# A change to a kernel

A Trainium2 kernel in Tile. Each change is traced through the code before it is run; then its result is given, and at the end why.

## The kernel

This version passes the check below.

~~~python
import itertools
from contextlib import ExitStack
import concourse.bass as bass
import concourse.tile as tile
from concourse import mybir
from concourse.masks import make_identity
from concourse._compat import with_exitstack
F32 = mybir.dt.float32
U8 = mybir.dt.uint8
AF = mybir.ActivationFunctionType
ALU = mybir.AluOpType
AX = mybir.AxisListType
PSUM = bass.MemoryType.PSUM
P = 128
BS = 32
EPS = 1e-5
MASKED = 3.0e38
FLOOR = -1.0e38
TINY = 1.0e-30
@with_exitstack
def xattn_ffn_kernel(
    ctx: ExitStack,
    tc: tile.TileContext,
    x: bass.AP,
    ctxT: bass.AP,
    mask: bass.AP,
    pbias: bass.AP,
    lnw: bass.AP,
    wqT: bass.AP,
    wkT: bass.AP,
    wvT: bass.AP,
    woT: bass.AP,
    wgT: bass.AP,
    wuT: bass.AP,
    wdT: bass.AP,
    ag: bass.AP,
    au: bass.AP,
    ad: bass.AP,
    out: bass.AP,
):
    nc = tc.nc
    B, S, D = x.shape
    H = pbias.shape[0]
    INTER = wgT.shape[1]
    T = B * S
    DC = D // P
    GH = 4
    NG = H // GH
    GW = GH * P
    TH = T // 512
    NI = (INTER + P - 1) // P
    assert S == P and D == 512 and T == 1024
    HC = DC // 2
    HW = GW // 2
    ADD, SUB = ALU.add, ALU.subtract
    def pools(stack):
        def pool(name, bufs=1, **kw):
            return stack.enter_context(tc.tile_pool(name=name, bufs=bufs, **kw))
        return pool
    pool = pools(ctx)
    const = pool("const")
    dram = pool("dram", space=bass.MemoryType.DRAM)
    acts = pool("acts", 18, reuse_waits="tile")
    work = pool("work", 2, side="right", reuse_waits="tile")
    small = pool("small", 4, side="right", reuse_waits="tile")
    proj, rows, attn = ExitStack(), ExitStack(), ExitStack()
    toks = pools(proj)("toks", reuse_waits="tile")
    spool = pools(proj)("spool", 2, reuse_waits="tile")
    wpool = pools(proj)("wpool", 3, reuse_waits="tile")
    hpool = pools(rows)("hpool", side="right", reuse_waits="tile")
    ps_mm, ps_tp, ps = (pools(attn)(f"ps{n}", 2, space=PSUM) for n in ("mm", "tp", "at"))
    def load_w(name, src):
        t = wpool.tile([P, DC, GW], F32, tag="w", name=name)
        nc.sync.dma_start(t, src.rearrange("(c p) n -> p c n", p=P))
        return t
    def load_kv(g):
        cols = bass.ts(g, GW)
        return load_w(f"wk{g}", wkT[:, cols]), load_w(f"wv{g}", wvT[:, cols])
    def load_q(g):
        return load_w(f"wq{g}", wqT[:, bass.ts(g, GW)])
    ctx_sb = toks.tile([P, DC + 3, T], F32, tag="ctx", name="ctx_sb")
    wk0 = wpool.tile([P, DC, GW], F32, tag="w", name="wk0")
    wv0 = wpool.tile([P, DC, GW], F32, tag="w", name="wv0")
    def load_part(eng, t, src, fh, cols):
        eng.dma_start(
            t[:, bass.ts(fh, HC), cols],
            src[bass.ts(fh, D // 2), cols].rearrange("(c p) n -> p c n", p=P),
        )
    lo, hi = slice(0, HW), slice(HW, GW)
    for c in (2, 3):
        nc.scalar.dma_start(wk0[:, c, lo], wkT[bass.ts(c, P), lo])
        nc.sync.dma_start(ctx_sb[:, c, :512], ctxT[bass.ts(c, P), :512])
    load_part(nc.scalar, wk0, wkT, 0, lo)
    load_part(nc.sync, ctx_sb, ctxT, 0, slice(0, 512))
    for fh in (1, 0):
        load_part(nc.scalar, wv0, wvT, fh, lo)
        load_part(nc.sync, ctx_sb, ctxT, fh, slice(512, T))
        load_part(nc.scalar, wk0, wkT, fh, hi)
    for fh in (1, 0):
        load_part(nc.scalar, wv0, wvT, fh, hi)
    kv_w = {0: (wk0, wv0)}
    x_in = [acts.tile([P, 2, D], F32, tag="a", name=f"x_{i}") for i in range(B // 2)]
    for b in range(B):
        nc.sync.dma_start(x_in[b // 2][:, b % 2, :], x[b])
    q_w = {0: load_q(0)}
    lnw_sb = const.tile([P, DC], F32, name="lnw_sb")
    nc.gpsimd.dma_start(lnw_sb, lnw.rearrange("(c p) -> p c", p=P))
    mask_u8 = work.tile([P, B, S], U8, tag="tt", name="mask_u8")
    nc.gpsimd.dma_start(mask_u8, mask.rearrange("b q k -> q b k"))
    ident = const.tile([P, P], F32, name="ident")
    make_identity(nc, ident)
    mneg = const.tile([P, B, S], F32, name="mneg")
    nc.vector.tensor_scalar(mneg, mask_u8, 1.0, MASKED, ALU.subtract, ALU.mult)
    ag_sb = const.tile([P, NI], F32, name="ag_sb")
    au_sb = const.tile([P, NI], F32, name="au_sb")
    ad_sb = const.tile([P, D], F32, name="ad_sb")
    def rstd_of(dst, src, scale):
        nc.vector.tensor_scalar(dst, src, scale, EPS, ALU.mult, ALU.add)
        nc.scalar.activation(dst, dst, AF.Sqrt)
        nc.vector.reciprocal(dst, dst)
    def moments(mv, b, st, src):
        nc.vector.bn_stats(st, src)
        nc.vector.bn_aggr(mv[:, b, :], st)
    def transposed(y, tp):
        for c in range(DC):
            nc.tensor.transpose(tp[:, c, :], y[:, bass.ts(c, P)], ident)
        return tp
    hT = hpool.tile([P, DC + 3, T], F32, tag="hT", name="hT")
    mv1 = const.tile([P, B, 2], F32, name="mv1")
    rs1 = const.tile([P, B], F32, name="rs1")
    def norm1(b):
        st = small.tile([P, nc.vector.BN_STATS_DIM], F32, tag="st", name=f"st_{b}")
        xb = x_in[b // 2][:, b % 2, :]
        moments(mv1, b, st, xb)
        rs = rs1[:, b : b + 1]
        rstd_of(rs, mv1[:, b, 1:2], 1.0)
        y = work.tile([P, D], F32, tag="s", name=f"y_{b}", bufs=3)
        nc.vector.tensor_scalar(
            y, xb, mv1[:, b, 0:1], rs, ALU.subtract, ALU.mult
        )
        sq = work.tile([P, D], F32, tag="aT", name=f"sq_{b}")
        ss = small.tile([P, 1], F32, tag="ss", name=f"ss_{b}")
        nc.scalar.activation(sq, y, AF.Square, accum_out=ss)
        rr = small.tile([P, 1], F32, tag="rr", name=f"rr_{b}")
        rstd_of(rr, ss, 1.0 / D)
        hn = work.tile([P, D], F32, tag="pT", name=f"hn_{b}", bufs=4)
        nc.scalar.activation(hn, y, AF.Copy, scale=rr)
        return b, hn
    def norm1_T(b, hn):
        tp = transposed(hn, ps_tp.tile([P, DC, P], F32, tag="pt", name="tp"))
        nc.vector.tensor_tensor(
            hT[:, :DC, bass.ts(b, S)], tp, lnw_sb.unsqueeze(2).to_broadcast([P, DC, P]), ALU.mult
        )
    def sums_a(eng, a11, a12, a21, a22, s1, s2, s4):
        eng.tensor_tensor(s1, a21, a22, ADD)
        eng.tensor_tensor(s2, s1, a11, SUB)
        eng.tensor_tensor(a21, a11, a21, SUB)
        eng.tensor_tensor(s4, a12, s2, SUB)
        return {1: a11, 2: a12, 3: s4, 4: a22, 5: s1, 6: s2, 7: a21}
    def sums_b(eng, b11, b12, b21, b22, t1, t2, t4, eng3=None):
        eng.tensor_tensor(t1, b12, b11, SUB)
        eng.tensor_tensor(t2, b22, t1, SUB)
        (eng3 or eng).tensor_tensor(b12, b22, b12, SUB)
        eng.tensor_tensor(t4, b21, t2, SUB)
        return {1: b11, 2: b21, 3: b22, 4: t4, 5: t1, 6: t2, 7: b12}
    def combine_rows(name, w):
        a11, a12 = w[:, :HC, :HW], w[:, HC:, :HW]
        a21, a22 = w[:, :HC, HW:], w[:, HC:, HW:]
        s = spool.tile([P, 3, HC, HW], F32, tag="S", name=f"S_{name}")
        s1, s2, s4 = s[:, 0], s[:, 1], s[:, 2]
        return sums_a(nc.gpsimd, a11, a12, a21, a22, s1, s2, s4)
    def combine_tokens(src):
        b11, b12 = src[:, :HC, :512], src[:, :HC, 512:]
        b21, b22 = src[:, HC:DC, :512], src[:, HC:DC, 512:]
        t1, t2, t4 = (
            src[:, DC + i, :].rearrange("p (c n) -> p c n", c=HC) for i in range(3)
        )
        return sums_b(nc.vector, b11, b12, b21, b22, t1, t2, t4, nc.gpsimd)
    def seven(name, tiles, product, part, pool, tag="mm"):
        def bank(i):
            return [
                pool.tile([P, 512], F32, tag=tag, name=f"mm_{name}_{i}_{t}") for t in tiles
            ]
        m = bank(2)
        for t in tiles:
            product(2, t, m[t], True)
            nc.scalar.copy(part(1, 1, t), m[t])
            yield
        m = bank(1)
        for t in tiles:
            product(1, t, m[t], True)
            nc.vector.tensor_tensor(part(1, 1, t), part(1, 1, t), m[t], ADD)
            yield
        for i, r, c in ((6, 1, 2), (7, 2, 2), (4, 2, 1)):
            for t in tiles:
                product(i, t, m[t], False)
                nc.scalar.copy(part(r, c, t), m[t])
                yield
        m = bank(5)
        for i, r, c in ((5, 2, 2), (3, 1, 2)):
            for t in tiles:
                product(i, t, m[t], i == 5)
                nc.vector.tensor_tensor(part(r, c, t), part(r, c, t), m[t], ADD)
                yield
    def project_T(name, w, src, heads):
        for j in range(GH):
            heads.append(acts.tile([P, T], F32, tag="a", name=f"{name}_{j}"))
        def product(i, t, out, first):
            for c in range(HC):
                nc.tensor.matmul(
                    out, w[i][:, c, bass.ts(t, P)], src[i][:, c, :],
                    start=(first and c == 0), stop=(c == HC - 1), skip_group_check=True,
                )
        def part(r, c, t):
            return heads[2 * (r - 1) + t][:, bass.ts(c - 1, 512)]
        yield from seven(name, range(2), product, part, ps_mm)
    def project_V(name, w, src, pairs, *banks):
        for i in range(B // 2):
            pairs.append(acts.tile([P, 2, GW], F32, tag="a", name=f"{name}_{i}"))
        def product(i, t, out, first):
            for k in range(2):
                for c in range(HC):
                    nc.tensor.matmul(
                        out[:, bass.ts(k, HW)],
                        src[i][:, c, bass.ts(2 * t + k, S)], w[i][:, c, :],
                        start=(first and k == 0 and c == 0), stop=(c == HC - 1),
                        skip_group_check=True,
                    )
        def part(r, c, t):
            return pairs[2 * (c - 1) + t][:, :, bass.ts(r - 1, HW)]
        yield from seven(name, range(2), product, part, *banks)
    def probabilities(g, b, qT, kT, pb):
        cols = bass.ts(b, S)
        n = f"{g}_{b}"
        s = work.tile([P, GH, S], F32, tag="s", name=f"s_{n}", bufs=3)
        nc.gpsimd.tensor_tensor(
            s, pb, mneg[:, b : b + 1, :].to_broadcast([P, GH, S]), ALU.add
        )
        sc = ps.tile([P, GH, S], F32, tag="sc", name=f"sc_{n}")
        for j in range(GH):
            nc.tensor.matmul(
                sc[:, j, :], qT[:, j, bass.ts(b % 2, S)], kT[j][:, cols], start=True, stop=True
            )
        nc.vector.tensor_tensor(s, sc, s, ALU.add)
        mx = small.tile([P, GH], F32, tag="mx", name=f"mx_{n}")
        nc.vector.tensor_reduce(mx, s, AX.X, ALU.max)
        nmx = small.tile([P, GH], F32, tag="nmx", name=f"nmx_{n}")
        nc.vector.tensor_scalar(nmx, mx, FLOOR, -1.0, ALU.max, ALU.mult)
        sm = small.tile([P, GH], F32, tag="sm", name=f"sm_{n}")
        for j in range(GH):
            nc.scalar.activation(
                s[:, j, :], s[:, j, :], AF.Exp,
                bias=nmx[:, j : j + 1], accum_out=sm[:, j : j + 1],
            )
        ri = small.tile([P, GH], F32, tag="ri", name=f"ri_{n}")
        nc.vector.tensor_scalar_max(ri, sm, TINY)
        nc.vector.reciprocal(ri, ri)
        nc.vector.tensor_tensor(
            s, s, ri.unsqueeze(2).to_broadcast([P, GH, S]), ALU.mult
        )
        return s
    turned = [
        dram.tile([4, BS, 4, GH * BS], F32, tag=f"turned{n}", name=f"turned_{n}")
        for n in range(4)
    ]
    turns = itertools.cycle(turned)
    def transpose_p(g, b, p):
        n = f"{g}_{b}"
        tt = work.tile([P, 4, GH, BS], F32, tag="tt", name=f"tt_{n}")
        nc.vector.transpose(tt, p.rearrange("q h (j r) -> q j h r", r=BS))
        d = next(turns)
        nc.sync.dma_start(
            d.rearrange("i c j n -> (i c) (j n)"), tt.rearrange("p j h c -> p (j h c)")
        )
        pT = work.tile([P, 4, GH, BS], F32, tag="pT", name=f"pT_{n}", bufs=4)
        for j in range(4):
            nc.sync.dma_start(
                pT[bass.ts(j, BS)].rearrange("r i h c -> r i (h c)"),
                d[:, :, j, :].rearrange("i r n -> r i n"),
            )
        return pT
    att = [
        [dram.tile([P, 2, GH, S], F32, name=f"att_{g}_{i}") for i in range(B // 2)]
        for g in range(NG)
    ]
    def attend(g, b, pT, v):
        n = f"{g}_{b}"
        av = ps.tile([P, GH, S], F32, tag="av", name=f"av_{n}")
        for j in range(GH):
            nc.tensor.matmul(
                av[:, j, :], v[b // 2][:, b % 2, bass.ts(j, P)], pT[:, :, j, :],
                start=True, stop=True,
            )
        aT = work.tile([P, GH, S], F32, tag="aT", name=f"aT_{n}")
        nc.scalar.copy(aT, av)
        nc.sync.dma_start(att[g][b // 2][:, b % 2], aT)
    pend = []
    def advance(lag):
        while len(pend) > lag:
            attend(*pend.pop(0))
    def kv(g, out):
        wk, wv = kv_w.pop(g)
        kT, v = [], []
        out[g] = kT, v
        keys = project_T(f"k{g}", combine_rows(f"k{g}", wk), ctx_t, kT)
        if g:
            yield from keys
            yield from project_V(f"v{g}", combine_rows(f"v{g}", wv), ctx_t, v, ps_mm)
        else:
            yield from itertools.islice(keys, 4)
            values = project_V(f"v{g}", combine_rows(f"v{g}", wv), ctx_t, v, ps, "sc")
            yield from itertools.islice(values, 4)
            yield from keys
            yield from values
    queries = [dram.tile([P, GH, T], F32, name=f"queries_{g}") for g in range(NG)]
    ctx_t = combine_tokens(ctx_sb)
    kvs = {}
    normed = []
    for n, _ in enumerate(kv(0, kvs)):
        if n % 2 == 1 and 5 <= n < 5 + 2 * B:
            normed.append(norm1((n - 5) // 2))
        if n % 2 == 1 and 11 <= n < 11 + 2 * B:
            norm1_T(*normed.pop(0))
    for n in normed:
        norm1_T(*n)
    h_t = combine_tokens(hT)
    res_scale = const.tile([P, B], F32, name="res_scale")
    res_bias = const.tile([P, B], F32, name="res_bias")
    nc.vector.tensor_scalar_add(res_scale, rs1, 1.0)
    nc.vector.tensor_tensor(res_bias, mv1[:, :, 0], rs1, ALU.mult)
    nc.vector.tensor_scalar_mul(res_bias, res_bias, -1.0)
    nf = INTER // P
    for t, src in ((ag_sb, ag), (au_sb, au)):
        nc.sync.dma_start(t[:, :nf], src[: nf * P].rearrange("(c p) -> p c", p=P))
        if INTER % P:
            nc.sync.dma_start(t[: INTER % P, nf : nf + 1], src[nf * P :].unsqueeze(1))
    nc.sync.dma_start(ad_sb, ad.partition_broadcast(P))
    for g in range(NG):
        if g + 1 < NG:
            q_w[g + 1] = load_q(g + 1)
        else:
            kv_w[1] = load_kv(1)
        heads = []
        for _ in project_T(f"q{g}", combine_rows(f"q{g}", q_w.pop(g)), h_t, heads):
            pass
        for j in range(GH):
            nc.sync.dma_start(queries[g][:, j, :], heads[j])
    rows.close()
    outp = ExitStack()
    wos = pools(outp)("wosA", 2, side="right", reuse_waits="tile")
    wo_t = {}
    def load_wo(g):
        src = woT[bass.ts(g, GW), :].rearrange("(c p) n -> p c n", p=P)
        if g == NG - 1:
            up, dn, t12, t4 = (
                acts.tile([P, 2, D], F32, tag="a", name=f"wo{g}_{k}") for k in range(4)
            )
            nc.sync.dma_start(up, src[:, :HC])
            nc.sync.dma_start(dn, src[:, HC:])
            t1, t2, t4 = (
                t.rearrange("p (c n) -> p c n", c=HC) for t in (t12[:, 0], t12[:, 1], t4[:, 0])
            )
        else:
            w = wos.tile([P, GH, D], F32, tag="w", name=f"wo{g}")
            nc.sync.dma_start(w, src)
            t = wos.tile([P, 3, HC, HW], F32, tag="T", name=f"T_o{g}")
            up, dn, t1, t2, t4 = w[:, :HC], w[:, HC:], t[:, 0], t[:, 1], t[:, 2]
        wo_t[g] = sums_b(
            nc.gpsimd, up[:, :, :HW], up[:, :, HW:], dn[:, :, :HW], dn[:, :, HW:], t1, t2, t4
        )
    def attended(g, i):
        a = acts.tile([P, 2, GH, S], F32, tag="a", name=f"a_{g}_{i}")
        nc.sync.dma_start(a, att[g][i])
        s = acts.tile([P, 3, HC, S], F32, tag="a", name=f"S_a{g}_{i}")
        return sums_a(
            nc.vector, a[:, 0, :HC], a[:, 0, HC:], a[:, 1, :HC], a[:, 1, HC:],
            s[:, 0], s[:, 1], s[:, 2],
        )
    def by_product(banks):
        return {n: banks[k // 2][:, k % 2, :] for k, n in enumerate((1, 2, 6, 7, 4, 5, 3))}
    def out_products(i, order, banks):
        m = by_product(banks)
        for g in order:
            sa = attended(g, i)
            for k, n in enumerate((1, 2, 6, 7, 4, 5, 3)):
                for c in range(HC):
                    nc.tensor.matmul(
                        m[n], sa[n][:, c, :], wo_t[g][n][:, c, :],
                        start=(g == order[0] and c == 0 and k % 2 == 0),
                        stop=(g == order[-1] and c == HC - 1), skip_group_check=True,
                    )
            yield
    def load_bias(g):
        pb = work.tile([P, GH, S], F32, tag="pb", name=f"pb{g}")
        nc.sync.dma_start(pb, pbias[g * GH : (g + 1) * GH].rearrange("h q k -> q h k"))
        return pb
    def load_queries(g, i):
        q = acts.tile([P, GH, 2 * S], F32, tag="a", name=f"q_{g}_{i}")
        nc.sync.dma_start(q, queries[g][:, :, bass.ts(i, 2 * S)])
        return q
    todo = [(g, i) for g in range(NG) for i in range(B // 2)]
    biases, ahead = {0: load_bias(0)}, {}
    for n in todo[:2]:
        ahead[n] = load_queries(*n)
    for g in range(NG):
        kT, v = kvs.pop(g)
        pb = biases.pop(g)
        if g + 1 < NG:
            biases[g + 1] = load_bias(g + 1)
        if g + 2 < NG:
            kv_w[g + 2] = load_kv(g + 2)
        products = kv(g + 1, kvs) if g + 1 < NG else iter(())
        if g in (1, 2):
            load_wo(g - 1)
        if g == NG - 1:
            proj.close()
            wos = pools(outp)("wosB", NG - 3, reuse_waits="tile")
            first_banks = [
                pl.tile([P, 2, HW], F32, tag=tag, name=f"m{k}_0")
                for k, (pl, tag) in enumerate(((ps_mm, "mm"), (ps_mm, "mm"), (ps_tp, "pt"), (ps_tp, "pt")))
            ]
            first_out = out_products(0, list(range(NG)), first_banks)
        for b in range(B):
            if b % 2 == 0:
                qT = ahead.pop((g, b // 2))
                at = todo.index((g, b // 2)) + 2
                if at < len(todo):
                    ahead[todo[at]] = load_queries(*todo[at])
            p = probabilities(g, b, qT, kT, pb)
            pend.append((g, b, transpose_p(g, b, p), v))
            advance(3)
            for _ in range(4 if b % 2 else 3):
                next(products, None)
            if g == NG - 1:
                if b < NG - 3:
                    load_wo(b + 2)
                if b < NG - 1:
                    next(first_out)
    load_wo(NG - 1)
    advance(0)
    next(first_out)
    attn.close()
    ps = pool("psO", 7, space=PSUM, reuse_waits="tile")
    mv2 = const.tile([P, B, 2], F32, name="mv2")
    rs2 = const.tile([P, B], F32, name="rs2")
    def residual(i, xs, m, banks):
        r1, r2 = xs[:, 0, :], xs[:, 1, :]
        u = work.tile([P, 2, HW], F32, tag="s", name=f"u_{i}", bufs=3)
        w = work.tile([P, HW], F32, tag="s", name=f"u7_{i}", bufs=3)
        nc.scalar.copy(u[:, 0], m[1])
        nc.vector.tensor_tensor(u[:, 1], u[:, 0], m[6], ADD)
        nc.vector.tensor_tensor(w, u[:, 1], m[7], ADD)
        nc.vector.tensor_tensor(r1[:, :HW], r1[:, :HW], m[2], ADD)
        nc.gpsimd.tensor_tensor(r1[:, :HW], r1[:, :HW], u[:, 0], ADD)
        nc.vector.tensor_tensor(r1[:, HW:], r1[:, HW:], m[5], ADD)
        nc.vector.tensor_tensor(r1[:, HW:], r1[:, HW:], m[3], ADD)
        nc.gpsimd.tensor_tensor(r1[:, HW:], r1[:, HW:], u[:, 1], ADD)
        nc.vector.tensor_tensor(r2, r2, banks[2][:].rearrange("p a n -> p (a n)"), ADD)
        nc.vector.tensor_tensor(
            r2.rearrange("p (a n) -> p a n", a=2), r2.rearrange("p (a n) -> p a n", a=2),
            w.unsqueeze(1).to_broadcast([P, 2, HW]), ADD,
        )
    h2 = {}
    def norm2(i, xs):
        for k in range(2):
            st = small.tile([P, nc.vector.BN_STATS_DIM], F32, tag="st", name=f"st2_{i}_{k}")
            moments(mv2, 2 * i + k, st, xs[:, k, :])
        pair = slice(2 * i, 2 * i + 2)
        rstd_of(rs2[:, pair], mv2[:, pair, 1], 1.0)
        ys = []
        for b in (2 * i, 2 * i + 1):
            y = work.tile([P, D], F32, tag="aT", name=f"y2_{b}")
            nc.vector.tensor_scalar(
                y, xs[:, b % 2, :], mv2[:, b, 0:1], rs2[:, b : b + 1], ALU.subtract, ALU.mult
            )
            ys.append((b, y))
        return ys
    def norm2_T(b, y):
        th, cols = b * S // 512, bass.ds(b * S % 512, S)
        if (0, th) not in h2:
            for f in range(2):
                h2[f, th] = acts.tile([P, HC, 512], F32, tag="a", name=f"h2_{f}_{th}")
        tp = transposed(y, ps.tile([P, DC, P], F32, tag="tp", name="tp2", bufs=1))
        nc.vector.tensor_copy(h2[0, th][:, :, cols], tp[:, :HC])
        nc.scalar.copy(h2[1, th][:, :, cols], tp[:, HC:])
    x1, ys, banks = [], [], first_banks
    for i in range(B // 2):
        last = i + 1 == B // 2
        order = [2, 3, 4, 5, 6, 7, 0, 1] if last else list(range(NG))
        if i:
            banks = [ps.tile([P, 2, HW], F32, tag="m", name=f"m{k}_{i}") for k in range(4)]
            for n, _ in enumerate(out_products(i, order, banks)):
                if n == 2:
                    for y in ys:
                        norm2_T(*y)
        m = by_product(banks)
        x1.append(acts.tile([P, 2, D], F32, tag="a", name=f"x1_{i}"))
        for k in range(2):
            b = 2 * i + k
            nc.sync.dma_start(x1[i][:, k, :], x[b])
            nc.scalar.activation(
                x1[i][:, k, :], x1[i][:, k, :], AF.Identity,
                bias=res_bias[:, b : b + 1], scale=res_scale[:, b : b + 1],
            )
        if last:
            outp.close()
        else:
            residual(i, x1[i], m, banks)
            ys = norm2(i, x1[i])
    fw = pool("fw", 4, reuse_waits="tile")
    wdp = pool("wdp", reuse_waits="tile")
    actp = pool("act", NI, reuse_waits="tile")
    NP = NI // 2
    def load_gate_up(i, eng=nc.sync):
        c0, n = i * 2 * P, min(2 * P, INTER - i * 2 * P)
        tiles = []
        for nm, src in (("wg", wgT), ("wu", wuT)):
            t = fw.tile([P, DC, 2 * P], F32, tag="w", name=f"{nm}_{i}")
            eng.dma_start(
                t[:, :, :n], src[:, c0 : c0 + n].rearrange("(c p) n -> p c n", p=P)
            )
            tiles.append(t)
        return tiles
    def load_down():
        t = wdp.tile([P, NI, D], F32, tag="wd", name="wd")
        full = INTER // P
        nc.sync.dma_start(t[:, :full, :], wdT[: full * P, :].rearrange("(c p) n -> p c n", p=P))
        if INTER % P:
            nc.sync.dma_start(t[: INTER % P, full, :], wdT[full * P :, :])
        return t
    act = [actp.tile([P, T], F32, tag="act", name=f"act_{ic}") for ic in range(NI)]
    alone = load_gate_up(NP, nc.gpsimd)
    gate_up = [load_gate_up(0, nc.gpsimd)]
    residual(i, x1[i], m, banks)
    ys = norm2(i, x1[i])
    def gated(act, gate, up, ic, m, sg):
        nc.scalar.activation(sg, gate, AF.Sigmoid, scale=ag_sb[:m, ic : ic + 1])
        nc.vector.scalar_tensor_tensor(
            sg, gate, ag_sb[:m, ic : ic + 1], sg, ALU.mult, ALU.mult
        )
        nc.vector.scalar_tensor_tensor(
            act, up, au_sb[:m, ic : ic + 1], sg, ALU.mult, ALU.mult
        )
    def last_slice(th):
        ic, m = NI - 1, INTER - (NI - 1) * P
        o = []
        for w, nm in zip(alone, ("gp", "up")):
            o.append(ps.tile([P, 512], F32, tag="m", name=f"{nm}_{th}"))
            for c in range(DC):
                nc.tensor.matmul(
                    o[-1][:m], w[:, c, :m], h2[c // HC, th][:, c % HC, :],
                    start=(c == 0), stop=(c == DC - 1),
                )
        sg = work.tile([P, 512], F32, tag="pT", name=f"sg_{th}", bufs=4)
        gated(act[ic][:m, bass.ts(th, 512)], o[0][:m], o[1][:m], ic, m, sg[:m])
    last_slice(0)
    for y in ys:
        norm2_T(*y)
    t1, t2, t3, t4 = (
        acts.tile([P, HC, 512], F32, tag="a", name=f"T{n}_h2") for n in range(1, 5)
    )
    nc.vector.tensor_tensor(t1, h2[0, 1], h2[0, 0], SUB)
    nc.gpsimd.tensor_tensor(t3, h2[1, 1], h2[0, 1], SUB)
    nc.vector.tensor_tensor(t2, h2[1, 1], t1, SUB)
    nc.vector.tensor_tensor(t4, h2[1, 0], t2, SUB)
    h2_t = {1: h2[0, 0], 2: h2[1, 0], 3: h2[1, 1], 4: t4, 5: t1, 6: t2, 7: t3}
    for i in range(NP):
        ws, gate = [], [acts.tile([P, T], F32, tag="a", name=f"gate_{i}_{r}") for r in range(2)]
        for nm, w in zip("gu", gate_up[i]):
            s = fw.tile([P, 3, HC, P], F32, tag="S", name=f"S_{nm}{i}")
            ws.append(sums_a(
                nc.gpsimd, w[:, :HC, :P], w[:, HC:, :P], w[:, :HC, P:], w[:, HC:, P:],
                s[:, 0], s[:, 1], s[:, 2],
            ))
        if i + 1 < NP:
            gate_up.append(load_gate_up(i + 1))
        if i == 0:
            wd = load_down()
        def product(n, t, out, first):
            for c in range(HC):
                nc.tensor.matmul(
                    out, ws[t][n][:, c, :], h2_t[n][:, c, :],
                    start=(first and c == 0), stop=(c == HC - 1), skip_group_check=True,
                )
        def part(r, c, t):
            return (gate[r - 1], act[2 * i + r - 1])[t][:, bass.ts(c - 1, 512)]
        for n, _ in enumerate(seven(f"f{i}", range(2), product, part, ps, "m")):
            if i == 0 and n == 3:
                last_slice(1)
        for r in range(2):
            ic = 2 * i + r
            sg = acts.tile([P, T], F32, tag="a", name=f"sg_{ic}")
            gated(act[ic], gate[r], act[ic], ic, P, sg)
    for b in range(B):
        r = work.tile([P, D], F32, tag="aT", name=f"r_{b}")
        parts = 1 if b + 1 < B else 2
        for k in range(parts):
            cols = bass.ts(k, D // parts)
            o = ps.tile([P, D // parts], F32, tag="m", name=f"dn_{b}_{k}")
            for n, ic in enumerate([NI - 1, *range(NI - 1)]):
                m = min(P, INTER - ic * P)
                nc.tensor.matmul(
                    o, act[ic][:m, bass.ts(b, S)], wd[:m, ic, cols],
                    start=(n == 0), stop=(n == NI - 1),
                )
            nc.vector.tensor_tensor(r[:, cols], o, ad_sb[:, cols], ALU.mult)
            nc.vector.tensor_tensor(r[:, cols], r[:, cols], x1[b // 2][:, b % 2, cols], ALU.add)
            nc.sync.dma_start(out[b][:, cols], r[:, cols])
_OUT = ((8, 128, 512), 'float32')
def kernel(**inputs):
    import numpy as _np
    import concourse.bacc as _bacc
    import concourse.tile as _tile
    from concourse import mybir as _mybir
    from concourse.bass_utils import run_bass_kernel_spmd as _run
    a = {k: _np.asarray(v) for k, v in inputs.items()}
    c = a["ctx_4096"]
    laid = {
        "x": a["x"],
        "ctxT": c.reshape(-1, c.shape[-1]).T,
        "mask": a["mask_BxSxS2_bk0"],
        "pbias": a["L0_xattn_position_bias"],
        "lnw": a["L0_xattn_ln_weight"],
        "wqT": a["L0_xattn_w_q"].T,
        "wkT": a["L0_xattn_w_k"].T,
        "wvT": a["L0_xattn_w_v"].T,
        "woT": a["L0_xattn_w_out"].T,
        "wgT": a["L0_ffn_Wg"].T,
        "wuT": a["L0_ffn_Wu"].T,
        "wdT": a["L0_ffn_Wd"].T,
        "ag": a["L0_ffn_ag"],
        "au": a["L0_ffn_au"],
        "ad": a["L0_ffn_ad"],
    }
    nc = _bacc.Bacc("TRN2", target_bir_lowering=False, num_devices=1)
    arrays, args = {}, []
    for name, v in laid.items():
        v = _np.ascontiguousarray(v)
        arrays[f"in_{name}_dram"] = v
        args.append(nc.dram_tensor(f"in_{name}_dram", v.shape, _mybir.dt.from_np(v.dtype), kind="ExternalInput").ap())
    args.append(nc.dram_tensor("out_0_dram", _OUT[0], _mybir.dt.from_np(_np.dtype(_OUT[1])), kind="ExternalOutput").ap())
    with _tile.TileContext(nc) as tc:
        xattn_ffn_kernel(tc, *args)
    r = _run(nc, [arrays], core_ids=[0])
    return r.results[0]["out_0_dram"]
~~~

## The check

Each version is built for the chip and then run in the instruction-level simulator with its race detector on. The run must end, and the outputs must be finite and agree with the reference within bounds. A version can fail by a data race, a semaphore race, a deadlock, NaN or inf, wrong values, a read of memory that it has not written, or a refusal by the build. The simulator fills memory that was never written with NaN and refuses most reads of bytes that still belong to an earlier tile. Tile gives a tile its slot at its first write; tiles of one tag take their slots in the order in which the code first writes them, while other ready work may be reordered; a deadlock over slots is found when the kernel is built. The race detector takes semaphore waits and drains, with what follows from them, as order. Queue order serves between TensorE's matmuls and transposes, except in the row-tile case below; on another engine it does not order a compute instruction's write after an earlier compute instruction's read, whatever the distance. It also counts as data races, when nothing orders them, two engines on one PSUM bank and 32-partition quadrant, reads included; two matmuls from different row tiles of one tiling mode into one bank and quadrant; and two Pool instructions in which different Q7 cores both read or both write the same 16 partitions, the cores being counted from each operand's start partition. A wait on an engine's compute instruction covers its earlier compute instructions. Most reads of SBUF or PSUM bytes last written under another tensor's name are refused, padding included.

## Change 1, to the kernel above

~~~diff
--- before.py
+++ after.py
@@ -61,14 +61,12 @@
     const = pool("const")
     dram = pool("dram", space=bass.MemoryType.DRAM)
     acts = pool("acts", 18, reuse_waits="tile")
-    work = pool("work", 2, side="right", reuse_waits="tile")
     small = pool("small", 4, side="right", reuse_waits="tile")
-    proj, rows, attn = ExitStack(), ExitStack(), ExitStack()
+    proj, first, attn = ExitStack(), ExitStack(), ExitStack()
     toks = pools(proj)("toks", reuse_waits="tile")
-    spool = pools(proj)("spool", 2, reuse_waits="tile")
-    wpool = pools(proj)("wpool", 3, reuse_waits="tile")
-    hpool = pools(rows)("hpool", side="right", reuse_waits="tile")
-    ps_mm, ps_tp, ps = (pools(attn)(f"ps{n}", 2, space=PSUM) for n in ("mm", "tp", "at"))
+    qw = [pools(first)(f"qw{n}", reuse_waits="tile") for n in range(2)]
+    hpool = pools(first)("hpool", side="right", reuse_waits="tile")
+    psq = pools(first)("psq", 2, space=PSUM)
     def load_w(name, src):
         t = wpool.tile([P, DC, GW], F32, tag="w", name=name)
         nc.sync.dma_start(t, src.rearrange("(c p) n -> p c n", p=P))
@@ -77,10 +75,12 @@
         cols = bass.ts(g, GW)
         return load_w(f"wk{g}", wkT[:, cols]), load_w(f"wv{g}", wvT[:, cols])
     def load_q(g):
-        return load_w(f"wq{g}", wqT[:, bass.ts(g, GW)])
+        w = qw[g % 2].tile([P, DC, GW], F32, tag="w", name=f"wq{g}")
+        nc.sync.dma_start(w, wqT[:, bass.ts(g, GW)].rearrange("(c p) n -> p c n", p=P))
+        return w
     ctx_sb = toks.tile([P, DC + 3, T], F32, tag="ctx", name="ctx_sb")
-    wk0 = wpool.tile([P, DC, GW], F32, tag="w", name="wk0")
-    wv0 = wpool.tile([P, DC, GW], F32, tag="w", name="wv0")
+    wk0 = qw[0].tile([P, DC, GW], F32, tag="w", name="wk0")
+    wv0 = qw[1].tile([P, DC, GW], F32, tag="w", name="wv0")
     def load_part(eng, t, src, fh, cols):
         eng.dma_start(
             t[:, bass.ts(fh, HC), cols],
@@ -102,10 +102,9 @@
     x_in = [acts.tile([P, 2, D], F32, tag="a", name=f"x_{i}") for i in range(B // 2)]
     for b in range(B):
         nc.sync.dma_start(x_in[b // 2][:, b % 2, :], x[b])
-    q_w = {0: load_q(0)}
     lnw_sb = const.tile([P, DC], F32, name="lnw_sb")
     nc.gpsimd.dma_start(lnw_sb, lnw.rearrange("(c p) -> p c", p=P))
-    mask_u8 = work.tile([P, B, S], U8, tag="tt", name="mask_u8")
+    mask_u8 = acts.tile([P, B, S], U8, tag="a", name="mask_u8")
     nc.gpsimd.dma_start(mask_u8, mask.rearrange("b q k -> q b k"))
     ident = const.tile([P, P], F32, name="ident")
     make_identity(nc, ident)
@@ -125,7 +124,7 @@
         for c in range(DC):
             nc.tensor.transpose(tp[:, c, :], y[:, bass.ts(c, P)], ident)
         return tp
-    hT = hpool.tile([P, DC + 3, T], F32, tag="hT", name="hT")
+    hT = hpool.tile([P, 7, 7, 256], F32, tag="hT", name="hT")
     mv1 = const.tile([P, B, 2], F32, name="mv1")
     rs1 = const.tile([P, B], F32, name="rs1")
     def norm1(b):
@@ -134,23 +133,25 @@
         moments(mv1, b, st, xb)
         rs = rs1[:, b : b + 1]
         rstd_of(rs, mv1[:, b, 1:2], 1.0)
-        y = work.tile([P, D], F32, tag="s", name=f"y_{b}", bufs=3)
+        yt = acts.tile([P, 2, D], F32, tag="a", name=f"y_{b}")
+        y, hn = yt[:, 0], yt[:, 1]
         nc.vector.tensor_scalar(
             y, xb, mv1[:, b, 0:1], rs, ALU.subtract, ALU.mult
         )
-        sq = work.tile([P, D], F32, tag="aT", name=f"sq_{b}")
         ss = small.tile([P, 1], F32, tag="ss", name=f"ss_{b}")
-        nc.scalar.activation(sq, y, AF.Square, accum_out=ss)
+        nc.scalar.activation(hn, y, AF.Square, accum_out=ss)
         rr = small.tile([P, 1], F32, tag="rr", name=f"rr_{b}")
         rstd_of(rr, ss, 1.0 / D)
-        hn = work.tile([P, D], F32, tag="pT", name=f"hn_{b}", bufs=4)
         nc.scalar.activation(hn, y, AF.Copy, scale=rr)
         return b, hn
     def norm1_T(b, hn):
-        tp = transposed(hn, ps_tp.tile([P, DC, P], F32, tag="pt", name="tp"))
-        nc.vector.tensor_tensor(
-            hT[:, :DC, bass.ts(b, S)], tp, lnw_sb.unsqueeze(2).to_broadcast([P, DC, P]), ALU.mult
-        )
+        tp = transposed(hn, psq.tile([P, DC, P], F32, tag="C", name="tp"))
+        th, tq, cols = b // 4, b // 2 % 2, bass.ts(b % 2, S)
+        for f in range(2):
+            nc.vector.tensor_tensor(
+                hT[:, 2 * f + th, tq : tq + 3 : 2, cols], tp[:, bass.ts(f, HC)],
+                lnw_sb[:, bass.ts(f, HC)].unsqueeze(2).to_broadcast([P, HC, P]), ALU.mult,
+            )
     def sums_a(eng, a11, a12, a21, a22, s1, s2, s4):
         eng.tensor_tensor(s1, a21, a22, ADD)
         eng.tensor_tensor(s2, s1, a11, SUB)
@@ -163,12 +164,12 @@
         (eng3 or eng).tensor_tensor(b12, b22, b12, SUB)
         eng.tensor_tensor(t4, b21, t2, SUB)
         return {1: b11, 2: b21, 3: b22, 4: t4, 5: t1, 6: t2, 7: b12}
-    def combine_rows(name, w):
+    def combine_rows(name, w, spool):
         a11, a12 = w[:, :HC, :HW], w[:, HC:, :HW]
         a21, a22 = w[:, :HC, HW:], w[:, HC:, HW:]
         s = spool.tile([P, 3, HC, HW], F32, tag="S", name=f"S_{name}")
         s1, s2, s4 = s[:, 0], s[:, 1], s[:, 2]
-        return sums_a(nc.gpsimd, a11, a12, a21, a22, s1, s2, s4)
+        return {"all": s, **sums_a(nc.gpsimd, a11, a12, a21, a22, s1, s2, s4)}
     def combine_tokens(src):
         b11, b12 = src[:, :HC, :512], src[:, :HC, 512:]
         b21, b22 = src[:, HC:DC, :512], src[:, HC:DC, 512:]
@@ -202,7 +203,7 @@
                 product(i, t, m[t], i == 5)
                 nc.vector.tensor_tensor(part(r, c, t), part(r, c, t), m[t], ADD)
                 yield
-    def project_T(name, w, src, heads):
+    def project_T(name, w, src, heads, *banks):
         for j in range(GH):
             heads.append(acts.tile([P, T], F32, tag="a", name=f"{name}_{j}"))
         def product(i, t, out, first):
@@ -213,7 +214,7 @@
                 )
         def part(r, c, t):
             return heads[2 * (r - 1) + t][:, bass.ts(c - 1, 512)]
-        yield from seven(name, range(2), product, part, ps_mm)
+        yield from seven(name, range(2), product, part, *banks)
     def project_V(name, w, src, pairs, *banks):
         for i in range(B // 2):
             pairs.append(acts.tile([P, 2, GW], F32, tag="a", name=f"{name}_{i}"))
@@ -229,6 +230,97 @@
         def part(r, c, t):
             return pairs[2 * (c - 1) + t][:, :, bass.ts(r - 1, HW)]
         yield from seven(name, range(2), product, part, *banks)
+    BLOCK = {1: 0, 7: 1, 2: 2, 3: 3, 5: 4, 6: 5, 4: 6}
+    def inner_tokens(v):
+        nc.vector.tensor_tensor(v[:, :, 4], v[:, :, 1], v[:, :, 0], SUB)
+        nc.vector.tensor_tensor(v[:, :, 5], v[:, :, 3], v[:, :, 4], SUB)
+        nc.vector.tensor_tensor(v[:, :, 6], v[:, :, 2], v[:, :, 5], SUB)
+    def inner_last(eng, v):
+        eng.tensor_tensor(v[:, :, 1], v[:, :, 3], v[:, :, 1], SUB)
+    def combine_tokens2():
+        def quad(n):
+            return hT[:, n, :4]
+        nc.vector.tensor_tensor(quad(4), quad(1), quad(0), SUB)
+        nc.vector.tensor_tensor(quad(5), quad(3), quad(4), SUB)
+        nc.gpsimd.tensor_tensor(quad(1), quad(3), quad(1), SUB)
+        nc.vector.tensor_tensor(quad(6), quad(2), quad(5), SUB)
+        inner_last(nc.gpsimd, hT[:, 0:3:2])
+        for v in (hT[:, 4:7], hT[:, 1:4:2]):
+            inner_tokens(v)
+            inner_last(nc.vector, v)
+    def combine_rows2(name, w, pool):
+        outer = combine_rows(name, w, pool)
+        raw = w.rearrange("p (m k) (n r c) -> p m n k r c", m=2, n=2, k=2, r=2)
+        i4 = pool.tile([P, 3, 2, 2, P], F32, tag="i4", name=f"i4_{name}")
+        i3 = pool.tile([P, 3, 3, P], F32, tag="i3", name=f"i3_{name}")
+        three = outer["all"]
+        def inner(at, s1, s2, s4):
+            return sums_a(nc.gpsimd, at(0, 0), at(1, 0), at(0, 1), at(1, 1), s1, s2, s4)
+        four = inner(lambda k, r: raw[:, :, :, k, r], *(i4[:, n] for n in range(3)))
+        rest = inner(lambda k, r: three[:, :, k, bass.ts(r, P)], *(i3[:, n] for n in range(3)))
+        def operand(i, k):
+            if i in (3, 5, 6):
+                return rest[k][:, {5: 0, 6: 1, 3: 2}[i]]
+            m, n = {1: (0, 0), 2: (1, 0), 7: (0, 1), 4: (1, 1)}[i]
+            return four[k][:, m, n]
+        return operand
+    STREAMS = {"A": (2, 1), "B": (6, 7), "C": (4, 5), "D": (3,)}
+    INNER = ((2, 1, 1), (1, 1, 1), (6, 1, 2), (7, 2, 2), (4, 2, 1), (5, 2, 2), (3, 1, 2))
+    def project_T2(name, w, dst, before):
+        kept, banks = {}, {}
+        for n, (k, r, c) in enumerate(INNER):
+            for tag, pair in STREAMS.items():
+                if k in (2, 1, 5):
+                    banks[tag] = psq.tile(
+                        [P, len(pair), 256], F32, tag=tag, name=f"mm_{name}_{tag}{k}"
+                    )
+                m = banks[tag]
+                for h, i in enumerate(pair):
+                    nc.tensor.matmul(
+                        m[:, h], w(i, k), hT[:, BLOCK[i], BLOCK[k]],
+                        start=(k in (2, 1, 5) and h == 0), stop=True, skip_group_check=True,
+                    )
+                if (tag, r) not in kept:
+                    kept[tag, r] = acts.tile(
+                        [P, 2, len(pair), 256], F32, tag="a", name=f"{name}_{tag}{r}"
+                    )
+                to = kept[tag, r][:, c - 1]
+                if k in (1, 5, 3):
+                    nc.vector.tensor_tensor(to, to, m, ADD)
+                else:
+                    nc.scalar.copy(to, m)
+            if k not in (1, 5, 3):
+                for _ in range(6):
+                    if before:
+                        before.pop(0)()
+        todo = []
+        def add(eng, a, b):
+            todo.append(lambda: eng.tensor_tensor(a, a, b, ADD))
+        def store(a, row, col, r):
+            todo.append(lambda: nc.sync.dma_start(
+                dst[:, 2 * row + r - 1, bass.ts(col, 512)].rearrange("p (q n) -> p q n", q=2), a
+            ))
+        parts = {}
+        for r in (1, 2):
+            for tag, pair in STREAMS.items():
+                for h, i in enumerate(pair):
+                    parts[i, r] = kept[tag, r][:, :, h]
+        for r in (1, 2):
+            m = {i: parts[i, r] for i in range(1, 8)}
+            add(nc.vector, m[2], m[1])
+            store(m[2], 0, 0, r)
+            add(nc.vector, m[6], m[1])
+        for r in (1, 2):
+            m = {i: parts[i, r] for i in range(1, 8)}
+            add(nc.vector, m[7], m[6])
+            add(nc.vector, m[6], m[5])
+            add(nc.gpsimd, m[5], m[7])
+            store(m[5], 1, 1, r)
+            add(nc.vector, m[4], m[7])
+            store(m[4], 1, 0, r)
+            add(nc.vector, m[6], m[3])
+            store(m[6], 0, 1, r)
+        return todo
     def probabilities(g, b, qT, kT, pb):
         cols = bass.ts(b, S)
         n = f"{g}_{b}"
@@ -302,13 +394,16 @@
         wk, wv = kv_w.pop(g)
         kT, v = [], []
         out[g] = kT, v
-        keys = project_T(f"k{g}", combine_rows(f"k{g}", wk), ctx_t, kT)
         if g:
-            yield from keys
-            yield from project_V(f"v{g}", combine_rows(f"v{g}", wv), ctx_t, v, ps_mm)
+            sk = combine_rows(f"k{g}", wk, spool)
+            yield from project_T(f"k{g}", sk, ctx_t, kT, ps_mm)
+            sv = combine_rows(f"v{g}", wv, spool)
+            yield from project_V(f"v{g}", sv, ctx_t, v, ps_mm)
         else:
+            keys = project_T(f"k{g}", combine_rows(f"k{g}", wk, qw[0]), ctx_t, kT, psq, "A")
             yield from itertools.islice(keys, 4)
-            values = project_V(f"v{g}", combine_rows(f"v{g}", wv), ctx_t, v, ps, "sc")
+            sv = combine_rows(f"v{g}", wv, qw[1])
+            values = project_V(f"v{g}", sv, ctx_t, v, psq, "B")
             yield from itertools.islice(values, 4)
             yield from keys
             yield from values
@@ -321,9 +416,14 @@
             normed.append(norm1((n - 5) // 2))
         if n % 2 == 1 and 11 <= n < 11 + 2 * B:
             norm1_T(*normed.pop(0))
+        if n == 11 + B:
+            inner_tokens(hT[:, 0:3:2])
     for n in normed:
         norm1_T(*n)
-    h_t = combine_tokens(hT)
+    combine_tokens2()
+    keys0 = dram.tile([P, GH, T], F32, name="keys0")
+    for j in range(GH):
+        nc.sync.dma_start(keys0[:, j], kvs[0][0][j])
     res_scale = const.tile([P, B], F32, name="res_scale")
     res_bias = const.tile([P, B], F32, name="res_bias")
     nc.vector.tensor_scalar_add(res_scale, rs1, 1.0)
@@ -335,17 +435,25 @@
         if INTER % P:
             nc.sync.dma_start(t[: INTER % P, nf : nf + 1], src[nf * P :].unsqueeze(1))
     nc.sync.dma_start(ad_sb, ad.partition_broadcast(P))
+    left, rows = [], combine_rows2("q0", load_q(0), qw[0])
     for g in range(NG):
+        now = rows
         if g + 1 < NG:
-            q_w[g + 1] = load_q(g + 1)
-        else:
-            kv_w[1] = load_kv(1)
-        heads = []
-        for _ in project_T(f"q{g}", combine_rows(f"q{g}", q_w.pop(g)), h_t, heads):
-            pass
-        for j in range(GH):
-            nc.sync.dma_start(queries[g][:, j, :], heads[j])
-    rows.close()
+            rows = combine_rows2(f"q{g + 1}", load_q(g + 1), qw[(g + 1) % 2])
+        left = project_T2(f"q{g}", now, queries[g], left)
+    for do in left:
+        do()
+    first.close()
+    spool = pools(proj)("spool", 2, reuse_waits="tile")
+    wpool = pools(proj)("wpool", 3, reuse_waits="tile")
+    work = pool("work", 2, side="right", reuse_waits="tile")
+    ps_mm, ps_tp, ps = (
+        pools(attn)(f"ps{n}", 2, space=PSUM, reuse_waits="tile") for n in ("mm", "tp", "at")
+    )
+    kv_w[1] = load_kv(1)
+    for j in range(GH):
+        kvs[0][0][j] = acts.tile([P, T], F32, tag="a", name=f"k0_{j}")
+        nc.sync.dma_start(kvs[0][0][j], keys0[:, j])
     outp = ExitStack()
     wos = pools(outp)("wosA", 2, side="right", reuse_waits="tile")
     wo_t = {}
~~~

### Trace

1. The hunks, in order.
 - Pools: `work` moves later. `qw` (two pools, one buffer), `hpool` and `psq` (two buffers) go on a stack named `first`; `spool`, `wpool` and the old PSUM pools open after it closes.
 - `load_q`, `wk0` and `wv0` use `qw`; `mask_u8` moves to an `acts` slot.
 - `hT` becomes `[P, 7, 7, 256]`. `norm1` keeps y and hn in one `acts` tile; `norm1_T` writes by block.
 - `combine_rows` takes a pool and also returns `"all"`; the projections take their banks.
 - New: `inner_tokens`, `inner_last`, `combine_tokens2`, `combine_rows2`, `project_T2` (two-level Winograd).
 - `kv(0)` uses `psq` tags A and B. The keys of group 0 go to DRAM `keys0` and return to `acts`. The query loop is rewritten.

2. SBUF in the first phase, bytes per partition. `acts` 18·4096 = 73728. `toks` 7·1024·4 = 28672. Each `qw`: w 8192, S 6144, i4 3·2·2·128·4 = 6144, i3 3·3·128·4 = 4608, so 25088, and 50176 for both. `hT` 49·256·4 = 50176. These make 202752. `const`: mneg 4096, ad 2048, ident 512, the remainder about 420 with 32-byte padding (INTER is not printed; NI near 11 is assumed). `small`: seven tags of 4·32 = 896. The sum is about 210720 against about 208 KiB. It fits with about 2 KiB to spare, unless the builder reserves more than the printed lines show.

3. Later space. After `first.close()` the space holds acts 72, toks 28, spool 12, wpool 24, work 26 and wosA 28 KiB: 190, plus about 8 for const and small. That fits. On the left, qw0 and qw1 lie above toks and close first; on the right, hpool lies above small. Both sides close last-in first-out, and `work` is opened before `wosA`.

4. PSUM. `psq` has tags A, B, C, D with two buffers: eight banks. Keys take two A tiles, values two B, `tp` C. After closing, mm 2, tp 2, sc 2 and av 2 again make eight, now with `reuse_waits="tile"`, since they take over bytes of `psq`.

5. Names. Could a closure meet an unset name? `work`, `spool`, `wpool` and `ps_mm` are read in `load_kv`, `probabilities` and the `g` branch of `kv`, all run after the assignment. `kv(0)` takes the else branch and uses `qw` and `psq`. The parameter `first` of each `product` merely shadows the stack. The repeated tile name `k0_0` has a precedent in `name="tp"`, though two of those can be live; the bytes are owned per tile.

6. `acts` slots before the queries. x takes 4, mask 1 until mneg is made, keys 4, values 4. `norm1` runs at n = 5, 7, 9, 11 and on to 19, and `norm1_T` from n = 11, so at most four y tiles live: 17 of 18 at worst. Square writes hn as scratch; Copy needs `rr`, which comes from that Square's `ss`, so it overwrites only afterwards.

7. `acts` slots in `project_T2`. With values 4, previous kept 8 and new kept 8, the total is 20. Does 18 deadlock? The r = 1 tiles are first written at n = 0: 4+8+4 = 16. The r = 2 tiles come at n = 3 (k = 7). By then `before` has popped six after n = 0 and six after n = 2 (k = 1 pops none). The first six are, for each r, m2+=m1, store m2, m6+=m1: the last uses of A1 and A2. The next six, r = 1: m7+=m6, m6+=m5, m5+=m7, store, m4+=m7, store: the last uses of C1. Three are free, so 16−3+4 = 17. It closes. The list has 6+16 = 22 entries and pops come after n = 0, 2, 3, 4: 24, so nothing is left over between groups.

8. Queue cycles. At g = 1 `load_q(2)` stands on the sync queue ahead of the stores of group 0, and the Pool sums for q2 stand ahead of the Pool m5+=m7. Both wait only for qw[0], released by project 0's matmuls. Those need PSUM evacuated by ScalarE and VectorE into tiles already granted. No return edge appears.

9. Token blocks. `norm1_T` writes `hT[:, 2 * f + th, tq : tq + 3 : 2, cols]`. b = 0: th 0, tq 0, inner 0 and 2. b = 3: th 0, tq 1, inner 1 and 3, columns 128–255. b = 7: th 1, tq 1. Outer 0..3 is thus b11, b12, b21, b22, agreeing with BLOCK, and likewise inside.
 `inner_tokens(hT[:, 0:3:2])` runs at n = 19, after pops at 11, 13, 15, 17 and 19, so b = 0..4 are written and token half 0 (b 0..3) is complete. kv(0) yields 28 times, so n = 19 occurs.

10. Is a raw value overwritten too early? `quad(4)` and `quad(6)` read inner 1 of blocks 0 and 2 before `inner_last(nc.gpsimd, hT[:, 0:3:2])` replaces it, and `quad(1)` is replaced after `quad(4)` read it. These are accesses of one tile on two engines, which Tile orders. Blocks 4–6 and then 1, 3 get their inner sums next, so all 49 blocks are written before the query matmuls.

11. Weights. `raw[:, :, :, k, r]` is [P, m, n, 128]; a11=(0,0), a12=at(1,0), a21=at(0,1), the same K-half and output-half roles as outside. Operands 1, 2, 7, 4 sit at (m,n) (0,0), (1,0), (0,1), (1,1); 7 is the a21 place after its in-place difference. `three` holds s1, s2, s4, hence 5→0, 6→1, 3→2. Pool operands are all SBUF and start at partition 0, so the cores keep to their own partitions.

12. Products. Each is K = 128, M = 128, N = 256. `start=(k in (2, 1, 5) and h == 0)` clears the bank; h = 1 lands on clear bits and overwrites. The Trainium skill's PSUM page states exactly that for disjoint columns. k = 6, 7, 4 add onto bank 1 and k = 3 onto bank 5. The results are c11 = m2+m1, c12 = m1+m6+m5+m3, c21 = m1+m6+m7+m4, c22 = m1+m6+m7+m5. Each kept part is copied before it is added to. An evacuation and the next matmul on that bank conflict on one tile, so Tile orders them.

13. Outer sum. m6+=m5 precedes m5+=m7, and m7 is already u3. Stores: m2 (0,0), m5 (1,1), m4 (1,0), m6 (0,1). Head 2·row+r−1 and columns 512·col + 256·q match the (n r c) split. `add` and `store` bind their arguments by call, so no late-binding fault arises.

14. Keys of group 0. Stores to `keys0` precede the reload through a DRAM tile, so the read is ordered after the write. `kvs[0][0][j]` is replaced in the list before the attention loop pops it. Slots then: values 4 + last kept 8 + 4 + two query tiles = 18, and kept tiles drain without them.

15. Weighing. The riskiest points are the 17 of 18 slots at n = 3, closed by the twelve earlier pops, and the SBUF sum in step 2, which fits narrowly on an assumed INTER. No ordering or arithmetic fault was found. Two Winograd levels in fp32 cost some rounding only. The forecast is a pass, with a refusal for space the main alternative.

Verdict before the run: it passes the check (chance of passing: 77 in 100).

### Result

The version passed the check. It also gave the right result on a Trainium2 chip.

## Why change 1 passed

A near version produced NaN or inf:

~~~text
NonfiniteError: queries_0_163 has 32768 nan elements, 25%
~~~

From that version to this one:

~~~diff
--- before.py
+++ after.py
@@ -232,9 +232,10 @@
         yield from seven(name, range(2), product, part, *banks)
     BLOCK = {1: 0, 7: 1, 2: 2, 3: 3, 5: 4, 6: 5, 4: 6}
-    def inner_tokens(eng, v):
-        eng.tensor_tensor(v[:, :, 4], v[:, :, 1], v[:, :, 0], SUB)
-        eng.tensor_tensor(v[:, :, 5], v[:, :, 3], v[:, :, 4], SUB)
+    def inner_tokens(v):
+        nc.vector.tensor_tensor(v[:, :, 4], v[:, :, 1], v[:, :, 0], SUB)
+        nc.vector.tensor_tensor(v[:, :, 5], v[:, :, 3], v[:, :, 4], SUB)
+        nc.vector.tensor_tensor(v[:, :, 6], v[:, :, 2], v[:, :, 5], SUB)
+    def inner_last(eng, v):
         eng.tensor_tensor(v[:, :, 1], v[:, :, 3], v[:, :, 1], SUB)
-        eng.tensor_tensor(v[:, :, 6], v[:, :, 2], v[:, :, 5], SUB)
     def combine_tokens2():
         def quad(n):
@@ -244,6 +245,8 @@
         nc.gpsimd.tensor_tensor(quad(1), quad(3), quad(1), SUB)
         nc.vector.tensor_tensor(quad(6), quad(2), quad(5), SUB)
-        inner_tokens(nc.vector, hT[:, 4:7])
-        inner_tokens(nc.vector, hT[:, 1:4:2])
+        inner_last(nc.gpsimd, hT[:, 0:3:2])
+        for v in (hT[:, 4:7], hT[:, 1:4:2]):
+            inner_tokens(v)
+            inner_last(nc.vector, v)
     def combine_rows2(name, w, pool):
         outer = combine_rows(name, w, pool)
@@ -288,5 +291,5 @@
                     nc.scalar.copy(to, m)
             if k not in (1, 5, 3):
-                for _ in range(4):
+                for _ in range(6):
                     if before:
                         before.pop(0)()
@@ -415,5 +418,5 @@
             norm1_T(*normed.pop(0))
         if n == 11 + B:
-            inner_tokens(nc.vector, hT[:, 0:3:2])
+            inner_tokens(hT[:, 0:3:2])
     for n in normed:
         norm1_T(*n)
~~~

The place that breaks most easily is the deferred output work of `project_T2`. It returns `todo` with 22 entries: two passes of three (6), then two of eight (16). The next call must run them all from `before`, because `left = project_T2(...)` then replaces the list and any remainder is lost. Pops follow the copies of k = 2, 6, 7 and 4, so `for _ in range(6):` allows 24 and empties the list.

The near version's `range(4)` allowed 16. The six entries dropped were the last ones for r = 2: three adds and the stores of m5, m4 and m6. The store of m4 is row 1, column half 0, r = 2, so head 3, columns 0 to 511 of `queries[0]` were never written.

`load_queries(0, 0)` reads 128·4·256 = 131072 elements. One head of four is 128·256 = 32768, or 25%, as the message says for `queries_0_163`. The message names the tensor and count; the link to this first load is inferred from the exact match, which `load_queries(0, 1)` would give as well. The rule comes from the code's count, and from the check, which fills unwritten memory with NaN.

The trace in hindsight. The forecast was right. Step 7 decided it: 6+16 = 22 entries against 24 pops, "so nothing is left over between groups". Recounted, this holds, and its breach is the fault that the message reports. The same diff also mends a second fault, which the message does not report: the near version's `inner_tokens` at n = 19 replaced inner block 1 of outer blocks 0 and 2 before `quad(4)` and `quad(6)` read it, the hazard that step 10 checks. Step 15 ranked the slot count at n = 3 above this drain, though the same pops serve both. Step 2 rested on an assumed INTER and on a builder reserve that is not printed; the pass settles that the space sufficed. It also settles the doubt about 17 of 18 slots in step 7 and the full 18 in step 14 as far as a build deadlock goes.

To carry over. When a change hands deferred adds and stores to the next call and then replaces the list, count entries against pops per call: a remainder leaves output regions unwritten.
